# A change to a kernel

A Trainium2 kernel in raw Bass. Each change is traced through the code before it is run; then its result is given, and at the end why.

## The inputs

From the reference program:

~~~python
kernel_name = 'mk_seq_postln_d1_jaxref_r4_1d5d1b'
~~~

The reference program's inputs, by name, type and shape:

~~~text
L0_attn_hidden_states: float32 [4, 512, 512]
L0_attn_Wq: float32 [512, 1024]
L0_attn_Wk: float32 [512, 1024]
L0_attn_Wv: float32 [512, 2048]
L0_attn_Wg: float32 [512, 2048]
L0_attn_Ws: float32 [512, 1024]
L0_attn_Wo: float32 [2048, 512]
L0_attn_g_norm_weight: float32 [128]
L0_ffn_U: float32 [8, 512, 64]
L0_ffn_V: float32 [8, 64, 512]
L0_ffn_W1: float32 [512, 512]
L0_ffn_b1: float32 [512]
L0_ffn_W2: float32 [512, 8]
L0_ffn_b2: float32 [8]
~~~

## The kernel

This version passes the check below. Parts that the changes do not touch are left out, as marked.

~~~python
from contextlib import ExitStack
import concourse.bass as bass
from concourse import mybir
from concourse.alu_op_type import AluOpType as ALU
ACT = mybir.ActivationFunctionType
F32 = mybir.dt.float32
F32R = mybir.dt.float32r
AX_X = mybir.AxisListType.X
P = 128
BANK = 512
B, T, D = 4, 512, 512
H, DK, DV, M = 16, 64, 128, 64
# ... lines 13 to 15 left out
KT = D // P
PAIRS = H // 2
CH = T // P
CELLS = PAIRS * B
VW = 2 * DV
NT = B * CH
KR = K_EXP * R_EXP
class Cell:
    def __init__(self, j, b):
        self.j, self.b = j, b
    def shifted(self, by):
        return Cell(self.j, self.b + by)
    @property
    def batch(self):
        return self.b % B
# ... lines 31 to 52 stand in the diff
        def sb(name, shape, dt=F32):
            return ctx.enter_context(nc.sbuf_tensor(name, shape, dt))
        def sem(name):
            return ctx.enter_context(nc.semaphore(name))
        self.acc = sb("acc", [P, NT, D])
        self.ident = sb("ident", [P, P])
        self.minus_half = sb("minus_half", [P, 2 * CH])
# ... lines 60 to 66 left out
        self.prep_turned, self.prep_hi, self.prep_lo = sem("prep_turned"), sem("prep_hi"), sem("prep_lo")
# ... lines 68 to 105 left out
    def prep_high(self, act, n, bank_):
        act.wait_ge(self.prep_turned, n + 1)
        self.nc.scalar.activation(self.prep_part(n, 0), bank_[:], ACT.Copy).then_inc(self.prep_hi, 1)
# ... lines 109 to 144 left out
    def x_turn(self, pe, g, kt, bank_):
        pe.wait_ge(self.x1_done, (g + 1) * CH)
        for t in range(CH):
            last = self.nc.tensor.transpose(bank_[:, t * P:(t + 1) * P], self.tile(g, t)[:, kt * P:(kt + 1) * P],
                                            self.ident[:])
        last.then_inc(self.x_turned, 1)
# ... lines 151 to 159 left out
        car = Carried(nc, whole)
# ... lines 161 to 185 left out
def attention(nc, whole, car, x, Wq, Wk, Wv, Wg, Ws, Wo, g_norm, U, V, W1, b1, W2, b2):
    acc, ident, minus_half = car.acc, car.ident, car.minus_half
    ctx = ExitStack()
    with ctx:
        def sb(name, shape, dt=F32):
            return ctx.enter_context(nc.sbuf_tensor(name, shape, dt))
        def bank(name):
            return whole.enter_context(nc.psum_tensor(name, [P, BANK], F32))
        def sem(name):
            return whole.enter_context(nc.semaphore(name))
# ... lines 196 to 206 left out
        e_t = sb("e_t", [P, 2, T])
        rz_t = sb("rz_t", [P, T])
        k_t = sb("k_t", [P, T])
        e_tok = sb("e_tok", [P, CH, 4, M])
        k_tok = sb("k_tok", [P, CH - 1, P])
        rz_tok = sb("rz_tok", [P, CH, P])
        hk = sb("hk", [P, CH - 1, P])
        hv = sb("hv", [P, CH - 1, DV])
        pz_t = sb("pz_t", [P, T])
        ws_t = sb("ws_t", [P, CH, 2, P])
        ok = sb("ok", [P, CH, 2, M])
        pz = sb("pz", [P, CH, 2, M])
        v_tok = sb("v_tok", [P, CH, VW])
        gate = sb("gate", [P, CH, VW])
# ... lines 221 to 236 stand in the diff
        esq = sb("esq", [P, 2 * CH])
        osq = sb("osq", [P, 2 * CH])
        ovar = sb("ovar", [P, 2 * CH])
        orstd = sb("orstd", [P, 2 * CH])
        PB = [bank("p0"), bank("p1")]
        TB = [bank("t0"), bank("t1")]
        SB = [bank("s0"), bank("s1")]
# ... lines 244 to 251 stand in the diff
        gn_in = sem("gn_in")
        w_hi_done = sem("w_hi_done")
        w_lo_done = sem("w_lo_done")
        wo_hi_done = sem("wo_hi_done")
        wo_lo_done = sem("wo_lo_done")
# ... lines 257 to 261 left out
        xt_lo_done = sem("xt_lo_done")
        s_proj, q_proj, k_proj, vg_proj = sem("s_proj"), sem("q_proj"), sem("k_proj"), sem("vg_proj")
        e_turned, k_turned, rz_turned = sem("e_turned"), sem("k_turned"), sem("rz_turned")
        y_turned, pz_turned = sem("y_turned"), sem("pz_turned")
        scores = sem("scores")
        hk_summed, ok_summed, hv_summed = sem("hk_summed"), sem("ok_summed"), sem("hv_summed")
        weights, values, rows = sem("weights"), sem("values"), sem("rows")
        s_clipped, e_done, z_done, rz_done = sem("s_clipped"), sem("e_done"), sem("z_done"), sem("rz_done")
        q_done, k_done, v_done, th_done, gate_done = (
            sem("q_done"), sem("k_done"), sem("v_done"), sem("th_done"), sem("gate_done"))
        e_tok_done, k_tok_done, rz_tok_done = sem("e_tok_done"), sem("k_tok_done"), sem("rz_tok_done")
        scores_masked, weights_masked = sem("scores_masked"), sem("weights_masked")
        hk_kept, hv_kept = sem("hk_kept"), sem("hv_kept")
        ok_scaled, top_done, ok_less_top, exp_done = (
            sem("ok_scaled"), sem("top_done"), sem("ok_less_top"), sem("exp_done"))
        pz_done, esum_done, esq_done = sem("pz_done"), sem("esum_done"), sem("esq_done")
        pz_t_done = sem("pz_t_done")
        e_tok_hi_done, e_tok_lo_done = sem("e_tok_hi_done"), sem("e_tok_lo_done")
        v_hi_done, v_lo_done = sem("v_hi_done"), sem("v_lo_done")
        osq_done, ovar_done, orstd_done = sem("osq_done"), sem("ovar_done"), sem("orstd_done")
        y_done, yt_hi_done, yt_lo_done = sem("y_done"), sem("yt_hi_done"), sem("yt_lo_done")
        added = sem("added")
        def tokens(c):
            return slice(c * P, (c + 1) * P)
# ... lines 286 to 305 left out
        def name_of(i):
            return "sqk" if i < 3 else "vg" if i < 7 else "wo"
        def part(i, which):
            if i < 3:
                return (wsqk_hi, wsqk_lo)[which][:, i, :, :].rearrange("p k n -> p (k n)")
# ... lines 311 to 317 stand in the diff
            return cell.j is None and cell.b == 0
        def sync_part(sp):
            xv = x.rearrange("b (n p) d -> b p n d", p=P)
            for c in range(CH):
                sp.dma_start(acc[:, c, :], xv[0, :, c, :]).then_inc(x0_in[c], 16)
# ... lines 323 to 325 left out
            for b in range(1, B - 1):
                sp.dma_start(acc[:, b * CH:(b + 1) * CH, :], xv[b]).then_inc(x_in[b], 16)
# ... lines 328 to 346 left out
            sp.wait_ge(vg_proj, CH * (CELLS - B + 2))
# ... lines 348 to 352 left out
            sp.dma_start(car.b2_row[:], b2.partition_broadcast(P)).then_inc(car.small_in, 16)
        def split_low(pool, J, i):
# ... lines 355 to 361 stand in the diff
            if last:
                car.norm1_rstd(pool, 0)
# ... lines 364 to 367 left out
            for c in range(CH - 1):
                pool.wait_ge(v_hi_done, cell.count(CH - 1, c + 1))
                nc.gpsimd.tensor_tensor(v_lo[:, c, :], v_tok[:, c, :], v_hi[:, c, :].bitcast(F32),
                                        ALU.subtract).then_inc(v_lo_done, 1)
            if J is not None:
                for i in range(3, 7):
                    split_low(pool, J, i)
# ... lines 375 to 382 stand in the diff
                                    pattern=[[-1, P]], channel_multiplier=1).then_inc(const_done, 1)
            nc.gpsimd.affine_select(out=causal[:], in_=causal[:], compare_op=ALU.is_ge, fill=0.0, base=0,
                                    pattern=[[1, P]], channel_multiplier=-1).then_inc(const_done, 1)
            nc.gpsimd.memset(minus_half[:], -0.5).then_inc(const_done, 1)
# ... lines 387 to 393 left out
        def split_high(act, J, i, release):
            wait_landed(act, J, i)
            if release is not None:
                act.wait_ge(*release)
            if i < 7:
                nc.scalar.activation(part(i, 0), raw[:, i % 3, :], ACT.Copy).then_inc(w_hi_done, 1)
            else:
                nc.scalar.activation(part(i, 0), raw[:, i % 3, :], ACT.Copy,
                                     scale=gn[:, 1:2]).then_inc(wo_hi_done, 1)
# ... lines 403 to 406 left out
        def queries_scalar(act, m):
            bk, _ = p_turn(m.shifted(-1), "q")
            ps = PB[bk]
            act.wait_ge(q_proj, m.count(1, 1))
            scale = float(DK) ** -0.5
            nc.scalar.activation(q_t[:], ps[:], ACT.Copy, scale=scale).then_inc(q_done, 1)
        def keys_scalar(act, m):
            bk, _ = p_turn(m.shifted(-1), "k")
            act.wait_ge(k_proj, m.count(1, 1))
            nc.scalar.activation(k_t[:], PB[bk][:], ACT.Copy).then_inc(k_done, 1)
        def values_scalar(act, cell, c):
            bk, _ = p_turn(cell, f"vg{c}")
            act.wait_ge(vg_proj, cell.count(CH, c + 1))
            nc.scalar.activation(v_tok[:, c, :], PB[bk][:, 0:VW], ACT.Copy).then_inc(v_done, 1)
            if c >= 2 or not first(cell):
                act.wait_ge(gate_done, cell.count(CH, c - 1))
            nc.scalar.activation(th[:, c % 2, :], PB[bk][:, VW:2 * VW], ACT.Tanh,
                                 scale=0.5).then_inc(th_done, 1)
        def values_high(act, cell, c):
            act.wait_ge(v_done, cell.count(CH, c + 1))
            nc.scalar.activation(v_hi[:, c, :], v_tok[:, c, :], ACT.Copy).then_inc(v_hi_done, 1)
# ... lines 428 to 505 stand in the diff
                    g = b * KT + kt
                    act.wait_ge(xt_turned, g + 1)
                    nc.scalar.activation(xt_hi[b][:, kt, :], XTB[g % 4][:], ACT.Copy).then_inc(xt_hi_done, 1)
            split_high(act, 0, 0, None)
            x_high(0)
            split_high(act, 0, 1, None)
            split_high(act, 0, 2, None)
            slots_scalar(act, Cell(None, 0))
# ... lines 514 to 524 stand in the diff
            act.wait_ge(gn_half, 1)
            for i in (7, 8):
                split_high(act, 0, i, None)
# ... lines 528 to 534 stand in the diff
            dve.wait_ge(s_proj, m.count(1, 1))
            nc.vector.tensor_scalar(e_t[:, m.b % 2, :], PB[bk][:], -CLAMP, CLAMP, ALU.max,
                                    ALU.min).then_inc(s_clipped, 1)
        def sums_vector(dve, m):
            dve.wait_ge(e_done, m.count(1, 1))
            e = e_t[:, m.b % 2, :]
            nc.vector.tensor_tensor_scan(rz_t[:], e, e, 0.0, ALU.add, ALU.bypass).then_inc(z_done, 1)
# ... lines 542 to 544 left out
        def scores_kept(dve, m, h):
            bk, _ = p_turn(m.shifted(-1), f"a{h}")
            dve.wait_ge(scores, m.count(2, h + 1))
            nc.vector.tensor_tensor(
                ws_t[:, :, h, :], PB[bk][:].rearrange("p (c t) -> p c t", c=CH),
                causal[:].rearrange("p (a t) -> p a t", a=1).broadcast_to([P, CH, P]),
                ALU.mult).then_inc(scores_masked, 1)
        def weights_kept(dve, cell, h):
            dve.wait_ge(weights, cell.count(2, h + 1))
            nc.vector.tensor_tensor(
                ww_t[:, :, h, :], SB[h][:].rearrange("p (c t) -> p c t", c=CH),
                causal[:].rearrange("p (a t) -> p a t", a=1).broadcast_to([P, CH, P]),
                ALU.mult).then_inc(weights_masked, 1)
        def gate_vector(dve, cell, c):
            bk, _ = p_turn(cell, f"vg{c}")
            dve.wait_ge(th_done, cell.count(CH, c + 1))
            if c == 0 and not first(cell):
                dve.wait_ge(y_done, cell.count(2 * CH, 0))
            nc.vector.scalar_tensor_tensor(out=gate[:, c, :], in0=th[:, c % 2, :], scalar=1.0,
                                           in1=PB[bk][:, VW:2 * VW], op0=ALU.add,
                                           op1=ALU.mult).then_inc(gate_done, 1)
        def y_vector(dve, prev):
            dve.wait_ge(orstd_done, prev.count(1, 1))
            dve.wait_ge(gate_done, prev.count(CH, CH))
            for c in range(CH):
                for h in range(2):
                    g = c * 2 + h
                    nc.vector.scalar_tensor_tensor(
# ... lines 573 to 592 stand in the diff
                if J == 0:
                    dve.wait_ge(gn_half, 1)
                dve.wait_ge(wo_hi_done, J * 2 + (i - 6))
# ... lines 596 to 605 stand in the diff
                    rows_own = slice(h * M, (h + 1) * M)
# ... lines 607 to 650 stand in the diff
                if c == 0 and cell.b == CELLS - 2:
                    dve.wait_ge(added, CH * (CELLS - B + 1))
                    car.norm1_stats(dve, 0)
# ... lines 654 to 685 stand in the diff
            nc.vector.memset(own[:], 0.0).then_inc(own_done, 1)
# ... lines 687 to 689 left out
            nc.vector.memset(own[0:M, 0, :], 1.0).then_inc(own_done, 1)
            nc.vector.memset(own[M:P, 1, :], 1.0).then_inc(own_done, 1)
            def x_low(b):
                for kt in range(KT):
                    g = b * KT + kt
                    dve.wait_ge(xt_hi_done, g + 1)
                    nc.vector.tensor_tensor(xt_lo[b][:, kt, :], XTB[g % 4][:], xt_hi[b][:, kt, :].bitcast(F32),
                                            ALU.subtract).then_inc(xt_lo_done, 1)
# ... lines 698 to 705 left out
            scores_kept(dve, m, 0)
            scores_kept(dve, m, 1)
            inverse_vector(dve, m)
# ... lines 709 to 725 stand in the diff
                nc.tensor.matmul(out_, lh, rh, start=(k == 0), stop=False)
                nc.tensor.matmul(out_, lh, rl, start=False, stop=False)
                last = nc.tensor.matmul(out_, ll, rh, start=False, stop=(k == n - 1))
            return last if done is None else last.then_inc(done, 1)
        def feature_proj(pe, m, i, done, turning=False):
            bk, before = p_turn(m.shifted(-1), "sqk"[i])
            wait_read(pe, p_read, before)
# ... lines 733 to 754 left out
        def token_proj(pe, cell, c):
            bk, before = p_turn(cell, f"vg{c}")
            wait_read(pe, p_read, before)
            if c == 0 and first(cell):
                pe.wait_ge(w_lo_done, 7)
            if c == 0 and cell.batch == 0 and not first(cell):
                pe.wait_ge(w_lo_done, (cell.b // B) * 7 + 7)
            t = tokens(c)
            b = cell.batch
            split_product(PB[bk][:], [((xt_hi[b][:, kt, t], xt_lo[b][:, kt, t]),
                                       (wvg_hi[:, kt, :], wvg_lo[:, kt, :])) for kt in range(KT)], vg_proj)
        def turned(bank_, blocks, done):
# ... lines 767 to 783 stand in the diff
            for c in range(CH):
                t = tokens(c)
                for h, own_rows in enumerate((slice(0, DK), slice(DK, P))):
                    mm = nc.tensor.matmul(banks[h][:, t], keys[own_rows, t], queries[own_rows, t],
                                          start=(c == 0), stop=True, skip_group_check=True)
                    if c == CH - 1:
                        mm.then_inc(done, 1)
        def scores_ahead(pe, m):
# ... lines 792 to 827 stand in the diff
                nc.tensor.matmul(o.rearrange("p (h m) -> p h m", h=2), ws_t[:, c, 0, :], e_tok[:, c, 1:4:2, :],
                                 start=(c == 0), stop=False)
                mm = nc.tensor.matmul(o.rearrange("p (h m) -> p h m", h=2), ws_t[:, c, 1, :], e_tok[:, c, 0:3:2, :],
# ... lines 831 to 841 stand in the diff
                    pe.wait_ge(hv_kept, cell.count(CH - 1, c))
                else:
                    pe.wait_ge(e_tok_lo_done, cell.count(1, 1))
                    pe.wait_ge(hk_kept, cell.count(CH - 1, CH - 1))
                parts = ((e_tok_hi, v_hi), (e_tok_hi, v_lo), (e_tok_lo, v_hi))
                for i, (e_part, v_part) in enumerate(parts):
                    mm = nc.tensor.matmul(XB[:, P:P + VW], e_part[:, c, :], v_part[:, c, :],
                                          start=(c == 0 and i == 0), stop=True, skip_group_check=True)
# ... lines 850 to 859 stand in the diff
            token_proj(pe, cell, 3)
# ... lines 861 to 896 stand in the diff
                for _ in range(n):
                    nc.tensor.transpose(TB[1][:, 0:P], ident[:], ident[:])
            m = Cell(None, 0)
            keep_warm(8)
            for c in range(CH):
                pe.wait_ge(x0_in[c], 16)
                for kt in range(KT):
                    mm = nc.tensor.transpose(XTB[kt][:, tokens(c)], acc[:, c, kt * P:(kt + 1) * P], ident[:])
                    if c == CH - 1:
                        mm.then_inc(xt_turned, 1)
            keep_warm(8)
            feature_proj(pe, m, 0, s_proj, turning=True)
            for b in range(1, B):
                pe.wait_ge(x_in[b], 16)
                for kt in range(KT):
                    g = b * KT + kt
                    if g >= 4:
                        pe.wait_ge(xt_lo_done, g - 3)
# ... lines 915 to 944 stand in the diff
        stage.sync, stage.gpsimd, stage.scalar, stage.vector, stage.tensor = (
# ... lines 946 to 952 left out
def experts(nc, whole, car, att, out):
    G = B
    acc, ident, tile = car.acc, car.ident, car.tile
    (w1_hi, w1_lo), (vt_hi, vt_lo), (ut_hi, ut_lo), (x1t_hi, x1t_lo) = car.w1, car.vt, car.ut, car.x1t
    ctx = ExitStack()
    with ctx:
        def sb(name, shape, dt=F32):
            return ctx.enter_context(nc.sbuf_tensor(name, shape, dt))
        def sem(name):
            return whole.enter_context(nc.semaphore(name))
# ... lines 963 to 972 left out
        AB, XT, WT, PREP = att.hidden_banks, att.turn_banks, att.weight_banks, att.prep_banks
        LB = WT[1]
# ... lines 975 to 983 left out
        rows, added = sem("f_rows"), sem("f_added")
# ... lines 985 to 1138 left out
            def tokens(t):
                return slice(t * P, (t + 1) * P)
# ... lines 1141 to 1238 left out
~~~

## The check

Each version is built for the chip and then run in the instruction-level simulator with its race detector on. The run must end, and the outputs must be finite and agree with the reference within bounds. A version can fail by a data race, a semaphore race, a deadlock, NaN or inf, wrong values, a read of memory that it has not written, or a refusal by the build. The simulator fills memory that was never written with NaN and refuses most reads of bytes that still belong to an earlier tile.

## Change 1, to the kernel above

~~~diff
--- before.py
+++ after.py
@@ -31,22 +31,34 @@
     def count(self, per_cell, k=0):
         fixed = per_cell * self.b + k
         return fixed if self.j is None else self.j * (per_cell * B) + fixed
-P_USES = ["vg0", "vg1", "wo0", "wo1", "wo2", "wo3", "vg2", "vg3", "s", "q", "k", "a0", "a1"]
-AHEAD = ("s", "q", "k", "a0", "a1")
+ROWS = ["wo0", "wo1", "wo2", "wo3"]
+P_USES = ["vg0", "vg1"] + ROWS + ["vg2", "vg3", "s", "k", "q", "a0", "a1"]
+LAST_USES = ["vg0", "vg1"] + ROWS + ["vg2", "xo0", "xo1", "xo2", "xo3", "vg3"]
+AHEAD = ("s", "k", "q", "a0", "a1")
 def p_turn(cell, use):
     def order(number):
-        if number == 0:
-            return [u for u in P_USES if u[:2] != "wo"]
+        if number < 2:
+            return [u for u in P_USES if u not in ROWS]
         if number == CELLS:
-            return [u for u in P_USES if u[:2] == "wo"]
+            return ROWS
         if number == CELLS - 1:
-            return [u for u in P_USES if u not in AHEAD]
+            return LAST_USES
         return P_USES
     line = [(-1, u) for u in AHEAD]
     line += [(n, u) for n in range(cell.b + 1) for u in order(n)]
     at = line.index((cell.b, use))
     n, before = line[at - 2] if at >= 2 else (None, None)
     return at % 2, None if n is None else (cell.shifted(n - cell.b), before)
+def rows_turn(of):
+    if of.b < CELLS - 2:
+        return of.shifted(2), "wo"
+    if of.b == CELLS - 2:
+        return of.shifted(1), "xo"
+    return of.shifted(1), "wo"
+def rows_of(turn, use):
+    if use[:2] == "xo" or turn.b == CELLS:
+        return turn.shifted(-1)
+    return turn.shifted(-2)
 class Carried:
     def __init__(self, nc, ctx):
         self.nc = nc
@@ -221,16 +233,15 @@
         th = sb("th", [P, 2, VW])
         e_tok_hi = sb("e_tok_hi", [P, CH - 1, P], F32R)
         e_tok_lo = sb("e_tok_lo", [P, CH - 1, P], F32R)
-        with ExitStack() as early:
-            v_hi = early.enter_context(nc.sbuf_tensor("v_hi", [P, CH - 1, VW], F32R))
-            v_lo = early.enter_context(nc.sbuf_tensor("v_lo", [P, CH - 1, VW], F32R))
+        v_hi = sb("v_hi", [P, CH - 1, VW], F32R)
+        v_lo = sb("v_lo", [P, CH - 1, VW], F32R)
         y = sb("y", [P, CH, 2, DV])
         ww_t = sb("ww_t", [P, CH, 2, P])
         q_t = sb("q_t", [P, T])
         yt_hi = sb("yt_hi", [P, 2, 2, 2, P], F32R)
         yt_lo = sb("yt_lo", [P, 2, 2, 2, P], F32R)
         causal = sb("causal", [P, P])
-        own = sb("own", [P, 2, DV])
+        own = sb("own", [P, 2, M])
         gn = sb("gn", [P, 2])
         top = sb("top", [P, 2 * CH])
         esum = sb("esum", [P, 2 * CH])
@@ -244,8 +255,10 @@
         OB = bank("o")
         XB = bank("xb")
         XTB = [SB[1], SB[0], OB, XB]
-        E_BANK, K_BANK, RZ_BANK, Y_BANK, PZ_BANK = TB[0], SB[1], TB[0], (TB[1], TB[0]), TB[1]
+        E_BANK, K_BANK, RZ_BANK, SLOT_BANK, PZ_BANK = TB[0], XB, TB[0], TB[0], TB[1]
         O_BANK = (OB, TB[1])
+        def y_bank(of, half):
+            return (TB[1], TB[0])[half] if of.b == CELLS - 1 else SB[half]
         x_in = [None] + [sem(f"x_in{b}") for b in range(1, B)]
         x0_in = [sem(f"x0_in{c}") for c in range(CH)]
         raw_in = [sem(f"raw_in{i}") for i in range(3)]
@@ -311,7 +324,7 @@
             if i < 7:
                 return (wvg_hi, wvg_lo)[which][:, i - 3, :]
             return (wo_hi, wo_lo)[which][:, i - 7, :]
-        bank_v0, bank_v1 = [PB[p_turn(Cell(None, CELLS - 1), use)[0]] for use in ("vg2", "vg3")]
+        bank_v0, bank_v1 = [PB[p_turn(Cell(None, CELLS - 1), use)[0]] for use in ("xo3", "vg3")]
         PREP = [SB[0], SB[1], SB[0], SB[1], bank_v0, bank_v1, TB[0], TB[1]]
         X1 = [bank_v0, TB[0], XB, bank_v1]
         def first(cell):
@@ -355,7 +368,12 @@
             pool.wait_ge(w_hi_done, J * 7 + (i + 1))
             nc.gpsimd.tensor_tensor(part(i, 1), raw[:, i % 3, :], part(i, 0).bitcast(F32),
                                     ALU.subtract).then_inc(w_lo_done, 1)
+        def power_gpsimd(pool, m):
+            pool.wait_ge(ovar_done, m.count(1, 1))
+            nc.gpsimd.tensor_tensor(orstd[:], ovar[:], minus_half[:], ALU.pow).then_inc(orstd_done, 1)
         def cell_gpsimd(pool, cell, J=None, last=False):
+            if not first(cell):
+                power_gpsimd(pool, cell.shifted(-1))
             if J is not None:
                 for i in range(3):
                     split_low(pool, J, i)
@@ -375,8 +393,8 @@
             if cell.b == CELLS - 2:
                 for kt in range(KT):
                     car.w1_low(pool, kt)
-            pool.wait_ge(ovar_done, cell.count(1, 1))
-            nc.gpsimd.tensor_tensor(orstd[:], ovar[:], minus_half[:], ALU.pow).then_inc(orstd_done, 1)
+            if last:
+                power_gpsimd(pool, cell)
         def gpsimd_part(pool):
             pool.wait_ge(own_done, 2)
             nc.gpsimd.affine_select(out=ident[:], in_=ident[:], compare_op=ALU.not_equal, fill=1.0, base=0,
@@ -428,78 +446,92 @@
         def slots_high(act):
             nc.scalar.activation(e_tok_hi[:].rearrange("p c (h m) -> p c h m", h=2), e_tok[:, 0:CH - 1, 1:3, :],
                                  ACT.Copy).then_inc(e_tok_hi_done, 1)
-        def y_high(act, cell, half):
-            prev = cell.shifted(-1)
-            act.wait_ge(y_turned, prev.count(2, half + 1))
-            nc.scalar.activation(yt_hi[:, half, :, :, :].rearrange("p c h t -> p (c h t)"), Y_BANK[half][:],
+        def y_high(act, of, half):
+            act.wait_ge(y_turned, of.count(2, half + 1))
+            nc.scalar.activation(yt_hi[:, half, :, :, :].rearrange("p c h t -> p (c h t)"), y_bank(of, half)[:],
                                  ACT.Copy).then_inc(yt_hi_done, 1)
+        def weights_scalar(act, m):
+            act.wait_ge(pz_turned, m.count(1, 1))
+            nc.scalar.activation(pz_t[:], PZ_BANK[:], ACT.Copy).then_inc(pz_t_done, 1)
+        def squares_scalar(act, m):
+            for h in range(2):
+                act.wait_ge(values, m.count(2, h + 1))
+                for c in range(CH):
+                    g = c * 2 + h
+                    nc.scalar.activation(y[:, c, h, :], O_BANK[h][:, c * DV:(c + 1) * DV],
+                                         ACT.Square, accum_out=osq[:, g:g + 1]).then_inc(osq_done, 1)
         def cell_scalar(act, cell, J=None, wo_J=None, last=False):
             nxt = cell.shifted(1)
+            if not first(cell):
+                weights_scalar(act, cell.shifted(-1))
             act.wait_ge(e_turned, cell.count(1, 1))
             nc.scalar.activation(e_tok[:, :, 1:3, :], E_BANK[:].rearrange("p (c h m) -> p c h m", c=CH, h=2),
                                  ACT.Copy).then_inc(e_tok_done, 1)
+            if not first(cell):
+                queries_scalar(act, cell)
             act.wait_ge(k_turned, cell.count(1, 1))
             nc.scalar.activation(k_tok[:].rearrange("p c n -> p (c n)"), K_BANK[:, 0:(CH - 1) * P],
                                  ACT.Copy).then_inc(k_tok_done, 1)
+            if first(cell):
+                values_scalar(act, cell, 0)
+                act.wait_ge(e_tok_done, 1)
+                slots_high(act)
+                values_high(act, cell, 0)
+                values_scalar(act, cell, 1)
+                values_high(act, cell, 1)
+            act.wait_ge(rz_turned, cell.count(1, 1))
+            nc.scalar.activation(rz_tok[:].rearrange("p c n -> p (c n)"), RZ_BANK[:], ACT.Copy).then_inc(rz_tok_done, 1)
+            if cell.b >= 2:
+                y_high(act, cell.shifted(-2), 0)
+                y_high(act, cell.shifted(-2), 1)
+            if not first(cell):
+                squares_scalar(act, cell.shifted(-1))
             if J is not None:
                 for i, used in ((0, s_proj), (1, q_proj), (2, k_proj)):
                     split_high(act, J, i, (used, J * B))
-            values_scalar(act, cell, 0)
-            if first(cell):
-                act.wait_ge(e_tok_done, 1)
+            if not first(cell):
+                act.wait_ge(e_tok_done, cell.count(1, 1))
                 slots_high(act)
+                values_scalar(act, cell, 0)
                 values_high(act, cell, 0)
-            values_scalar(act, cell, 1)
-            act.wait_ge(rz_turned, cell.count(1, 1))
-            nc.scalar.activation(rz_tok[:].rearrange("p c n -> p (c n)"), RZ_BANK[:], ACT.Copy).then_inc(rz_tok_done, 1)
-            if not first(cell):
-                y_high(act, cell, 0)
-                y_high(act, cell, 1)
-            if not first(cell):
-                act.wait_ge(ok_summed, cell.count(1, 1))
-                slots_high(act)
-                values_high(act, cell, 0)
-            values_high(act, cell, 1)
             act.wait_ge(ok_less_top, cell.count(1, 1))
             flat = ok[:].rearrange("p c h m -> p (c h m)")
             nc.scalar.activation(flat, flat, ACT.Exp).then_inc(exp_done, 1)
+            if not first(cell):
+                values_scalar(act, cell, 1)
+                values_high(act, cell, 1)
             if last:
-                car.prep_high(act, 0, PREP[0])
-                car.prep_high(act, 1, PREP[1])
+                y_high(act, cell.shifted(-1), 0)
+                y_high(act, cell.shifted(-1), 1)
             if cell.b == CELLS - 2:
                 for kt in range(KT):
                     car.w1_high(act, kt)
                 car.w2_high(act)
             values_scalar(act, cell, 2)
             values_high(act, cell, 2)
-            act.wait_ge(pz_turned, cell.count(1, 1))
-            nc.scalar.activation(pz_t[:], PZ_BANK[:], ACT.Copy).then_inc(pz_t_done, 1)
             if last:
+                car.prep_high(act, 0, PREP[0])
+                car.prep_high(act, 1, PREP[1])
+                weights_scalar(act, cell)
                 car.prep_high(act, 2, PREP[2])
                 car.prep_high(act, 3, PREP[3])
             values_scalar(act, cell, 3)
             if J is not None:
                 for i in range(3, 6):
                     split_high(act, J, i, (vg_proj, J * (B * CH)))
+            if wo_J is not None:
+                for i in (7, 8):
+                    split_high(act, wo_J, i, (rows, wo_J * (B * CH)))
             if not last:
                 slots_scalar(act, nxt)
-                queries_scalar(act, nxt)
             if J is not None:
                 split_high(act, J, 6, (vg_proj, J * (B * CH)))
             if not last:
                 keys_scalar(act, nxt)
-            if wo_J is not None:
-                for i in (7, 8):
-                    split_high(act, wo_J, i, (rows, wo_J * (B * CH)))
             if last:
                 for kt in range(KT):
                     car.x_high(act, 0, kt, X1[kt])
-            for h in range(2):
-                act.wait_ge(values, cell.count(2, h + 1))
-                for c in range(CH):
-                    g = c * 2 + h
-                    nc.scalar.activation(y[:, c, h, :], O_BANK[h][:, c * DV:(c + 1) * DV],
-                                         ACT.Square, accum_out=osq[:, g:g + 1]).then_inc(osq_done, 1)
+                squares_scalar(act, cell)
         def scalar_part(act):
             def x_high(b):
                 for kt in range(KT):
@@ -514,11 +546,11 @@
             split_high(act, 0, 3, None)
             x_high(1)
             split_high(act, 0, 4, None)
-            queries_scalar(act, Cell(None, 0))
+            keys_scalar(act, Cell(None, 0))
             split_high(act, 0, 5, None)
             x_high(2)
             split_high(act, 0, 6, None)
-            keys_scalar(act, Cell(None, 0))
+            queries_scalar(act, Cell(None, 0))
             x_high(3)
             act.wait_ge(gn_in, 16)
             nc.scalar.activation(gn[:, 1:2], gn[:, 0:1], ACT.Copy, scale=0.5).then_inc(gn_half, 1)
@@ -528,7 +560,7 @@
             cell_scalar(act, Cell(None, 0))
             for n in range(1, CELLS - 1):
                 cell_scalar(act, Cell(None, n), (n + 1) // B if n % B == B - 1 else None,
-                            n // B if n % B == 0 else None)
+                            n // B if n > B and n % B == 1 else None)
             cell_scalar(act, Cell(None, CELLS - 1), last=True)
         def slots_vector(dve, m):
             bk, _ = p_turn(m.shifted(-1), "s")
@@ -573,20 +605,19 @@
                         out=y[:, c, h, :], in0=O_BANK[h][:, c * DV:(c + 1) * DV],
                         scalar=orstd[:, g:g + 1], in1=gate[:, c, h * DV:(h + 1) * DV],
                         op0=ALU.mult, op1=ALU.mult).then_inc(y_done, 1)
-        def y_low(dve, cell, half):
-            prev = cell.shifted(-1)
-            dve.wait_ge(yt_hi_done, prev.count(2, half + 1))
-            nc.vector.tensor_tensor(yt_lo[:, half, :, :, :].rearrange("p c h t -> p (c h t)"), Y_BANK[half][:],
+        def y_low(dve, of, half):
+            dve.wait_ge(yt_hi_done, of.count(2, half + 1))
+            nc.vector.tensor_tensor(yt_lo[:, half, :, :, :].rearrange("p c h t -> p (c h t)"), y_bank(of, half)[:],
                                     yt_hi[:, half, :, :, :].rearrange("p c h t -> p (c h t)").bitcast(F32),
                                     ALU.subtract).then_inc(yt_lo_done, 1)
         def kept(dve, cell, c, summed, done, dst, src, rows_own):
             dve.wait_ge(summed, cell.count(CH - 1, c + 1))
             nc.vector.tensor_tensor(dst, src, rows_own, ALU.mult).then_inc(done, 1)
-        def add_rows(dve, cell, c):
-            prev = cell.shifted(-1)
-            bk, _ = p_turn(cell, f"wo{c}")
-            a = acc[:, prev.batch * CH + c, :]
-            dve.wait_ge(rows, prev.count(CH, c + 1))
+        def add_rows(dve, of, c):
+            turn, use = rows_turn(of)
+            bk, _ = p_turn(turn, f"{use}{c}")
+            a = acc[:, of.batch * CH + c, :]
+            dve.wait_ge(rows, of.count(CH, c + 1))
             nc.vector.tensor_tensor(a, PB[bk][:], a, ALU.add).then_inc(added, 1)
         def low_rows(dve, J):
             for i in (7, 8):
@@ -596,10 +627,14 @@
                 nc.vector.scalar_tensor_tensor(out=part(i, 1), in0=raw[:, i % 3, :], scalar=gn[:, 1:2],
                                                in1=part(i, 0).bitcast(F32), op0=ALU.mult,
                                                op1=ALU.subtract).then_inc(wo_lo_done, 1)
+        def variance_vector(dve, m):
+            dve.wait_ge(osq_done, m.count(2 * CH, 2 * CH))
+            dve.wait_ge(esq_done, m.count(1, 1))
+            nc.vector.scalar_tensor_tensor(out=ovar[:], in0=osq[:], scalar=1.0 / DV, in1=esq[:], op0=ALU.mult,
+                                           op1=ALU.add).then_inc(ovar_done, 1)
         def cell_vector(dve, cell, wo_J=None, last=False):
-            nxt = cell.shifted(1)
-            if not first(cell):
-                y_vector(dve, cell.shifted(-1))
+            nxt, prev, done_rows = cell.shifted(1), cell.shifted(-1), cell.shifted(-2)
+            with_rows = cell.b >= 2
             def keep_values(c):
                 dve.wait_ge(hv_summed, cell.count(CH - 1, c + 1))
                 for h in range(2):
@@ -607,44 +642,61 @@
                     copied = nc.vector.tensor_copy(hv[rows_own, c, :], XB[rows_own, P + h * DV:P + (h + 1) * DV])
                 copied.then_inc(hv_kept, 1)
             def keep_keys(c):
-                kept(dve, cell, c, hk_summed, hk_kept, hk[:, c, :], XB[:, 0:P], own[:, :, 0:M])
-            gate_vector(dve, cell, 0)
-            keep_keys(0)
-            keep_keys(1)
-            gate_vector(dve, cell, 1)
-            keep_keys(2)
-            if not first(cell):
-                y_low(dve, cell, 0)
-                y_low(dve, cell, 1)
+                kept(dve, cell, c, hk_summed, hk_kept, hk[:, c, :], XB[:, 0:P], own[:])
+            if first(cell):
+                gate_vector(dve, cell, 0)
+                keep_keys(0)
+                keep_keys(1)
+                gate_vector(dve, cell, 1)
+                keep_keys(2)
+            else:
+                weights_kept(dve, prev, 0)
+                weights_kept(dve, prev, 1)
+                scores_kept(dve, cell, 0)
+                keep_keys(0)
+                scores_kept(dve, cell, 1)
+                if with_rows:
+                    y_low(dve, done_rows, 0)
+                keep_keys(1)
+                if with_rows:
+                    y_low(dve, done_rows, 1)
+                keep_keys(2)
+                variance_vector(dve, prev)
+                y_vector(dve, prev)
             flat = ok[:].rearrange("p c h m -> p (c h m)")
             groups = ok[:].rearrange("p c h m -> p (c h) m")
             dve.wait_ge(ok_summed, cell.count(1, 1))
             dve.wait_ge(rz_tok_done, cell.count(1, 1))
-            nc.vector.tensor_tensor(flat, OB[:], rz_tok[:].rearrange("p c n -> p (c n)"),
+            nc.vector.tensor_tensor(flat, SLOT_BANK[:], rz_tok[:].rearrange("p c n -> p (c n)"),
                                     ALU.mult).then_inc(ok_scaled, 1)
             dve.wait_ge(ok_scaled, cell.count(1, 1))
             nc.vector.tensor_reduce(top[:], groups, AX_X, ALU.max).then_inc(top_done, 1)
             if not first(cell):
-                add_rows(dve, cell, 0)
+                gate_vector(dve, cell, 0)
             dve.wait_ge(top_done, cell.count(1, 1))
             nc.vector.tensor_tensor(groups, groups,
                                     top[:].rearrange("p (g a) -> p g a", a=1).broadcast_to([P, 2 * CH, M]),
                                     ALU.subtract).then_inc(ok_less_top, 1)
-            if not first(cell):
-                add_rows(dve, cell, 1)
+            if first(cell):
+                keep_values(0)
             else:
-                keep_values(0)
+                gate_vector(dve, cell, 1)
             dve.wait_ge(exp_done, cell.count(1, 1))
             nc.vector.tensor_tensor(pz[:].rearrange("p c h m -> p (c h m)"), flat,
                                     rz_tok[:].rearrange("p c n -> p (c n)"), ALU.mult).then_inc(pz_done, 1)
-            if not first(cell):
-                add_rows(dve, cell, 2)
+            if with_rows:
+                add_rows(dve, done_rows, 0)
+                add_rows(dve, done_rows, 1)
             nc.vector.tensor_reduce(esum[:], groups, AX_X, ALU.add).then_inc(esum_done, 1)
             dve.wait_ge(esum_done, cell.count(1, 1))
             nc.vector.scalar_tensor_tensor(out=esq[:], in0=esum[:], scalar=EPS, in1=esum[:], op0=ALU.mult,
                                            op1=ALU.mult).then_inc(esq_done, 1)
-            if not first(cell):
-                add_rows(dve, cell, 3)
+            if with_rows:
+                add_rows(dve, done_rows, 2)
+                add_rows(dve, done_rows, 3)
+            if last:
+                y_low(dve, prev, 0)
+                y_low(dve, prev, 1)
             for c in range(CH - 1):
                 if c > 0 or not first(cell):
                     keep_values(c)
@@ -654,32 +706,30 @@
                 if c == 2 and cell.b == CELLS - 2:
                     car.w2_low(dve)
                 if c == 0 and last:
+                    gate_vector(dve, cell, 2)
+                    for i in range(CH):
+                        add_rows(dve, prev, i)
                     car.prep_low(dve, 0, PREP[0])
                     car.prep_low(dve, 1, PREP[1])
                 if c == 1 and last:
                     car.norm1_apply(dve, 0)
                     car.prep_low(dve, 2, PREP[2])
                     car.prep_low(dve, 3, PREP[3])
-                if c < 2:
+                    gate_vector(dve, cell, 3)
+                if c < 2 and not last:
                     gate_vector(dve, cell, c + 2)
             if not last:
                 slots_vector(dve, nxt)
                 sums_vector(dve, nxt)
                 inverse_vector(dve, nxt)
-            weights_kept(dve, cell, 0)
-            weights_kept(dve, cell, 1)
-            if last:
+            else:
+                weights_kept(dve, cell, 0)
+                weights_kept(dve, cell, 1)
                 for kt in range(KT):
                     car.x_low(dve, 0, kt, X1[kt])
-            if not last:
-                scores_kept(dve, nxt, 0)
-                scores_kept(dve, nxt, 1)
+                variance_vector(dve, cell)
             if wo_J is not None:
                 low_rows(dve, wo_J)
-            dve.wait_ge(osq_done, cell.count(2 * CH, 2 * CH))
-            dve.wait_ge(esq_done, cell.count(1, 1))
-            nc.vector.scalar_tensor_tensor(out=ovar[:], in0=osq[:], scalar=1.0 / DV, in1=esq[:], op0=ALU.mult,
-                                           op1=ALU.add).then_inc(ovar_done, 1)
         def vector_part(dve):
             nc.vector.memset(ident[:], 0.0).then_inc(own_done, 1)
             nc.vector.memset(causal[:], 1.0).then_inc(own_done, 1)
@@ -709,17 +759,19 @@
             dve.wait_ge(own_done, 6)
             cell_vector(dve, m, 0)
             for n in range(1, CELLS):
-                cell_vector(dve, Cell(None, n), n // B if n % B == 0 else None, last=n == CELLS - 1)
+                cell_vector(dve, Cell(None, n), n // B if n > B and n % B == 1 else None, last=n == CELLS - 1)
         p_read = {"s": (s_clipped, 1, 2), "q": (q_done, 1, 2), "k": (k_done, 1, 2),
                   "a0": (scores_masked, 2, 3), "a1": (scores_masked, 2, 4)}
         for c in range(CH):
             p_read[f"vg{c}"] = (gate_done, CH, c + 1)
-            p_read[f"wo{c}"] = (added, CH, c + 1 - CH)
         def wait_read(pe, read, before):
             if before is not None:
                 its_cell, use = before
-                done, per_cell, k = read[use]
-                pe.wait_ge(done, its_cell.count(per_cell, k))
+                if use[1:2] == "o":
+                    pe.wait_ge(added, rows_of(its_cell, use).count(CH, int(use[2]) + 1))
+                else:
+                    done, per_cell, k = read[use]
+                    pe.wait_ge(done, its_cell.count(per_cell, k))
         def split_product(out_, terms, done=None):
             n = len(terms)
             for k, ((lh, ll), (rh, rl)) in enumerate(terms):
@@ -767,17 +819,17 @@
             for i, blk in enumerate(blocks):
                 last = nc.tensor.transpose(bank_[:, i * P:(i + 1) * P], blk, ident[:])
             last.then_inc(done, 1)
-        def turned_y(pe, cell, half):
-            pe.wait_ge(y_done, cell.count(2 * CH, 0))
-            turned(Y_BANK[half], [y[:, c, h, :] for c in (2 * half, 2 * half + 1) for h in range(2)], y_turned)
-        def output_rows(pe, cell, c):
-            prev = cell.shifted(-1)
-            bk, before = p_turn(cell, f"wo{c}")
+        def turned_y(pe, of, half):
+            pe.wait_ge(y_done, of.count(2 * CH, 2 * CH))
+            turned(y_bank(of, half), [y[:, c, h, :] for c in (2 * half, 2 * half + 1) for h in range(2)], y_turned)
+        def output_rows(pe, of, c):
+            turn, use = rows_turn(of)
+            bk, before = p_turn(turn, f"{use}{c}")
             wait_read(pe, p_read, before)
-            pe.wait_ge(yt_lo_done, prev.count(2, c // 2 + 1))
+            pe.wait_ge(yt_lo_done, of.count(2, c // 2 + 1))
             if c == 0:
-                if prev.batch == 0:
-                    pe.wait_ge(wo_lo_done, (prev.b // B) * 2 + 2)
+                if of.batch == 0:
+                    pe.wait_ge(wo_lo_done, (of.b // B) * 2 + 2)
             split_product(PB[bk][:], [((yt_hi[:, c // 2, c % 2, h, :], yt_lo[:, c // 2, c % 2, h, :]),
                                        (wo_hi[:, h, :], wo_lo[:, h, :])) for h in range(2)], rows)
         def head_blocks(banks, keys, queries, done):
@@ -792,36 +844,75 @@
             pe.wait_ge(q_done, m.count(1, 1))
             pe.wait_ge(k_done, m.count(1, 1))
             head_blocks([PB[p_turn(m.shifted(-1), use)[0]] for use in ("a0", "a1")], k_t, q_t, scores)
+        def turned_shares(pe, m):
+            pe.wait_ge(pz_done, m.count(1, 1))
+            turned(PZ_BANK, [pz[:, c, :, :].rearrange("p h m -> p (h m)") for c in range(CH)], pz_turned)
+        def slot_weights(pe, m):
+            pe.wait_ge(pz_t_done, m.count(1, 1))
+            head_blocks(SB, e_t[:, m.b % 2, :], pz_t, weights)
+        def carried_values(pe, m):
+            pe.wait_ge(hv_kept, m.count(CH - 1, CH - 1))
+            for c in range(1, CH):
+                for h in range(2):
+                    rows_own = slice(h * M, (h + 1) * M)
+                    nc.tensor.matmul(O_BANK[h][:, c * DV:(c + 1) * DV], pz_t[rows_own, tokens(c)],
+                                     hv[rows_own, c - 1, :], start=(c == 1), stop=True, skip_group_check=True)
+        def own_values(pe, m, h):
+            pe.wait_ge(v_done, m.count(CH, CH))
+            pe.wait_ge(weights_masked, m.count(2, 2))
+            for c in range(CH):
+                mm = nc.tensor.matmul(O_BANK[h][:, c * DV:(c + 1) * DV], ww_t[:, c, h, :],
+                                      v_tok[:, c, h * DV:(h + 1) * DV],
+                                      start=False, stop=True, skip_group_check=True)
+            mm.then_inc(values, 1)
         def cell_tensor(pe, cell, last=False):
-            nxt = cell.shifted(1)
+            nxt, prev, done_rows = cell.shifted(1), cell.shifted(-1), cell.shifted(-2)
+            with_rows = cell.b >= 2
             e = e_t[:, cell.b % 2, :]
-            pe.wait_ge(e_done, cell.count(1, 1))
-            turned(E_BANK, [e[:, tokens(c)] for c in range(CH)], e_turned)
-            if first(cell):
-                pe.wait_ge(xt_lo_done, B * KT)
-            turned(K_BANK, [k_t[:, tokens(c)] for c in range(CH - 1)], k_turned)
             def running_keys(c):
                 if c > 0:
                     pe.wait_ge(hk_kept, cell.count(CH - 1, c))
                 nc.tensor.matmul(XB[:, 0:P], k_tok[:, c, :], e_tok[:, c, 1:3, :].rearrange("p h m -> p (h m)"),
                                  start=(c == 0), stop=True, skip_group_check=True).then_inc(hk_summed, 1)
-            token_proj(pe, cell, 0)
+            if not first(cell):
+                if with_rows:
+                    pe.wait_ge(y_done, done_rows.count(2 * CH, 2 * CH))
+                turned_shares(pe, prev)
+            pe.wait_ge(e_done, cell.count(1, 1))
+            turned(E_BANK, [e[:, tokens(c)] for c in range(CH)], e_turned)
+            if first(cell):
+                pe.wait_ge(xt_lo_done, B * KT)
+            else:
+                pe.wait_ge(hv_kept, cell.count(CH - 1, 0))
+            pe.wait_ge(k_done, cell.count(1, 1))
+            turned(K_BANK, [k_t[:, tokens(c)] for c in range(CH - 1)], k_turned)
+            if first(cell):
+                token_proj(pe, cell, 0)
+            else:
+                slot_weights(pe, prev)
+                scores_ahead(pe, cell)
+                carried_values(pe, prev)
             pe.wait_ge(e_tok_done, cell.count(1, 1))
             pe.wait_ge(k_tok_done, cell.count(1, 1))
             running_keys(0)
-            token_proj(pe, cell, 1)
-            running_keys(1)
+            if first(cell):
+                token_proj(pe, cell, 1)
+                running_keys(1)
             pe.wait_ge(rz_done, cell.count(1, 1))
             turned(RZ_BANK, [rz_t[:, tokens(c)] for c in range(CH)], rz_turned)
+            if with_rows:
+                pe.wait_ge(weights_masked, prev.count(2, 2))
+                turned_y(pe, done_rows, 0)
+                turned_y(pe, done_rows, 1)
             if not first(cell):
-                turned_y(pe, cell, 0)
+                own_values(pe, prev, 0)
+                running_keys(1)
+                own_values(pe, prev, 1)
             running_keys(2)
             pe.wait_ge(scores_masked, cell.count(2, 2))
+            pe.wait_ge(rz_tok_done, cell.count(1, 1))
             for c in range(CH):
-                if c == 2 and not first(cell):
-                    pe.wait_ge(rz_tok_done, cell.count(1, 1))
-                    turned_y(pe, cell, 1)
-                o = OB[:, c * P:(c + 1) * P]
+                o = SLOT_BANK[:, c * P:(c + 1) * P]
                 if c > 0:
                     pe.wait_ge(hk_kept, cell.count(CH - 1, c))
                     nc.tensor.matmul(o, q_t[:, tokens(c)], hk[:, c - 1, :], start=True, stop=False)
@@ -831,11 +922,14 @@
                                       start=False, stop=True)
             mm.then_inc(ok_summed, 1)
             if not first(cell):
+                token_proj(pe, cell, 0)
+                token_proj(pe, cell, 1)
+            if with_rows:
                 for c in range(CH):
-                    output_rows(pe, cell, c)
+                    output_rows(pe, done_rows, c)
             if last:
-                car.prep_turn(pe, 0, PREP[0])
-                car.prep_turn(pe, 1, PREP[1])
+                turned_y(pe, prev, 0)
+                turned_y(pe, prev, 1)
             def running_values(c):
                 pe.wait_ge(v_lo_done, cell.count(CH - 1, c + 1))
                 if c > 0:
@@ -850,10 +944,14 @@
                 mm.then_inc(hv_summed, 1)
             running_values(0)
             token_proj(pe, cell, 2)
+            if last:
+                for c in range(CH):
+                    output_rows(pe, prev, c)
+                car.prep_turn(pe, 0, PREP[0])
+                car.prep_turn(pe, 1, PREP[1])
             running_values(1)
-            pe.wait_ge(pz_done, cell.count(1, 1))
-            turned(PZ_BANK, [pz[:, c, :, :].rearrange("p h m -> p (h m)") for c in range(CH)], pz_turned)
             if last:
+                turned_shares(pe, cell)
                 for n in (2, 3):
                     pe.wait_ge(car.prep_lo, n - 1)
                     car.prep_turn(pe, n, PREP[n])
@@ -861,36 +959,20 @@
             running_values(2)
             if not last:
                 feature_proj(pe, nxt, 0, s_proj)
+                feature_proj(pe, nxt, 2, k_proj)
                 feature_proj(pe, nxt, 1, q_proj)
-                feature_proj(pe, nxt, 2, k_proj)
-            else:
-                pe.wait_ge(car.prep_lo, KT)
-            pe.wait_ge(pz_t_done, cell.count(1, 1))
-            pe.wait_ge(k_tok_done, cell.count(1, 1))
-            head_blocks(SB, e, pz_t, weights)
-            pe.wait_ge(hv_kept, cell.count(CH - 1, CH - 1))
-            for c in range(1, CH):
-                for h in range(2):
-                    rows_own = slice(h * M, (h + 1) * M)
-                    nc.tensor.matmul(O_BANK[h][:, c * DV:(c + 1) * DV], pz_t[rows_own, tokens(c)],
-                                     hv[rows_own, c - 1, :], start=(c == 1), stop=True, skip_group_check=True)
-            if not last:
-                scores_ahead(pe, nxt)
-            else:
-                for kt in range(KT):
-                    if kt == 0:
-                        pe.wait_ge(gate_done, cell.count(CH, CH - 1))
-                    if kt == KT - 1:
-                        pe.wait_ge(gate_done, cell.count(CH, CH))
-                    car.x_turn(pe, 0, kt, X1[kt])
-            pe.wait_ge(v_done, cell.count(CH, CH))
-            pe.wait_ge(weights_masked, cell.count(2, 2))
-            for h in range(2):
-                for c in range(CH):
-                    mm = nc.tensor.matmul(O_BANK[h][:, c * DV:(c + 1) * DV], ww_t[:, c, h, :],
-                                          v_tok[:, c, h * DV:(h + 1) * DV],
-                                          start=False, stop=True, skip_group_check=True)
-                mm.then_inc(values, 1)
+                return
+            pe.wait_ge(car.prep_lo, KT)
+            slot_weights(pe, cell)
+            carried_values(pe, cell)
+            for kt in range(KT):
+                if kt == 0:
+                    pe.wait_ge(added, cell.count(CH, 0))
+                if kt == KT - 1:
+                    pe.wait_ge(gate_done, cell.count(CH, CH))
+                car.x_turn(pe, 0, kt, X1[kt])
+            own_values(pe, cell, 0)
+            own_values(pe, cell, 1)
         def tensor_part(pe):
             pe.wait_ge(const_done, 1)
             def keep_warm(n):
@@ -915,30 +997,32 @@
                     for c in range(CH):
                         mm = nc.tensor.transpose(XTB[g % 4][:, tokens(c)], acc[:, b * CH + c, kt * P:(kt + 1) * P], ident[:])
                     mm.then_inc(xt_turned, 1)
-                if b < 3:
-                    feature_proj(pe, m, b, (s_proj, q_proj, k_proj)[b])
+                if b == 1:
+                    feature_proj(pe, m, 2, k_proj)
+                if b == 2:
+                    feature_proj(pe, m, 1, q_proj)
             scores_ahead(pe, m)
             cell_tensor(pe, m)
             for b in range(1, CELLS):
                 cell_tensor(pe, Cell(None, b), last=b == CELLS - 1)
         def tail_turns(pe):
-            turned_y(pe, Cell(None, CELLS), 0)
-            turned_y(pe, Cell(None, CELLS), 1)
+            turned_y(pe, Cell(None, CELLS - 1), 0)
+            turned_y(pe, Cell(None, CELLS - 1), 1)
         def tail_rows(pe):
             pe.wait_ge(car.prep_lo, 6)
             for c in range(CH):
-                output_rows(pe, Cell(None, CELLS), c)
+                output_rows(pe, Cell(None, CELLS - 1), c)
         def tail_turns_high(act):
-            y_high(act, Cell(None, CELLS), 0)
-            y_high(act, Cell(None, CELLS), 1)
+            y_high(act, Cell(None, CELLS - 1), 0)
+            y_high(act, Cell(None, CELLS - 1), 1)
         def tail_outputs(dve):
             y_vector(dve, Cell(None, CELLS - 1))
         def tail_turns_low(dve):
-            y_low(dve, Cell(None, CELLS), 0)
-            y_low(dve, Cell(None, CELLS), 1)
+            y_low(dve, Cell(None, CELLS - 1), 0)
+            y_low(dve, Cell(None, CELLS - 1), 1)
         def tail_sums(dve):
             for c in range(CH):
-                add_rows(dve, Cell(None, CELLS), c)
+                add_rows(dve, Cell(None, CELLS - 1), c)
         def wait_tail_sums(pe):
             pe.wait_ge(added, CH * CELLS)
         stage = Stage()
~~~

### Trace

1. Hunks in order.
- `P_USES`, `LAST_USES`, `rows_turn`, `rows_of`: the turn order of the two PB banks.
- `v_hi`, `v_lo` become ordinary tensors; `own` shrinks to [P,2,M].
- `K_BANK` is XB, `SLOT_BANK` is TB[0], `y_bank` is SB or TB.
- `bank_v0` follows "xo3".
- `power_gpsimd`: moves to the next cell; touches ovar, orstd.
- Scalar: shares, queries, squares and y_high move a cell on; wo splits move from n%4==0 to n%4==1.
- Vector: weights_kept, scores_kept, variance and y_vector move a cell on; rows move two cells on.
- `wait_read`: row uses wait on `added`.
- Tensor: `turned_shares`, `slot_weights`, `carried_values` and `own_values` move a cell on.
- Start: k is projected before q. Tail: `Cell(None, CELLS - 1)`.

2. PB order. CELLS = 32. Does PE issue follow the list? Middle cell n: `scores_ahead` (a0, a1 of turn n-1), vg0, vg1, wo0..3, vg2, vg3, s, k, q. That is the list. Turns 0 and 1 have no rows, matching `with_rows = cell.b >= 2`. Turn 31 issues vg0 vg1 wo0..3 vg2 xo0..3 vg3, as in `LAST_USES`. Turn 32 issues ROWS. `scores_ahead` has no `wait_read`, but a0 follows k and a1 follows q, and it waits on `k_done` and `q_done`. Closed.

3. Row waits. wo2 in cell n follows wo0, so PE waits `added` at 4(n-2)+1, which `add_rows(dve, done_rows, 0)` meets. In turn 31, wo maps to cell 29 and xo to cell 30. xo0 follows wo3 (added 120), xo1 follows vg2 (`gate_done` 127), and DVE runs `gate_vector(cell, 2)` before the xo adds. vg3 follows xo2 (added 123). wo0 of turn 32 follows xo3 (124). `use[1:2] == "o"` selects only the row names. Closed.

4. `v_hi` and `v_lo`. They formerly left the stack before `y` was allocated, so `y` and `ww_t` could share those bytes. Now `y` lives across the next cell's `values_high`; sharing would be fatal, and separate tensors remove it. Growth is 6144 - 512 = 5632 bytes per partition; other tensors are left out, so the total cannot be formed. `own[:]` has the shape of the old `own[:, :, 0:M]`, and its two memsets still fit. Open only as to space.

5. TB[0]: E, RZ, slot sums. E of cell n: are slot sums of n-1 read? `turned_shares` first waits `pz_done` n, and pz follows `ok_scaled` on DVE. RZ follows `e_tok_done`. Slot sums follow `pe.wait_ge(rz_tok_done, cell.count(1, 1))`. Closed.

6. XB. K transposes wait `hv_kept` 3n, so the values of n-1 have been read; in cell 0, `xt_lo_done` 16. `running_keys(0)` waits `k_tok_done` and starts with start=True, which clears the bank's bits. `running_values(0)` clears them again, after the slot loop waited for all three `hk_kept`. Closed.

7. SB. `slot_weights(prev)` in cell n overwrites y of n-3. The rows of n-3, issued in cell n-1, waited `yt_lo_done` for both halves, and y_low follows `yt_hi_done`. `turned_y` of n-2 waits `weights_masked` 2n. In cell 1 the earlier data are the x turns, covered by `xt_lo_done`. Closed.

8. OB and TB[1]. Cell n≥2 first waits `y_done` 8(n-1), the end of `y_vector(n-2)`. PZ goes to TB[1]; `slot_weights` waits `pz_t_done` before `carried_values` writes there. start=(c == 1) clears the bank's bits, so c=2 and 3 overwrite, and block 0 is overwritten by `own_values` with start=False. The two heads' row tiles go to different banks. The Trainium skill, PSUM page, gives this bit behaviour and warns of row tiles sharing one bank. Closed.

9. Can squares destroy y of n-2 before it is turned? `squares_scalar(n-1)` writes y after ACT waited `y_turned` of n-2 for both halves. `y_vector(n-1)` waits orstd, from ovar, from all osq. In cell 31, y of 30 is turned, y_high waits for it, and `squares_scalar(cell)` comes at the end. Closed.

10. Other lifetimes. e_t slot (n-1)%2 is refilled by `slots_vector(n+1)`, after `s_proj` n+2, which PE issues after `slot_weights(n-1)`; the TensorE page says matmuls complete in program order. v_tok of n-1: ACT passes `values` for both heads before `values_scalar(cell, 0)`. hv of n-1 is read before `running_values(0)` of n can raise `hv_summed`. pz_t is rewritten only after the later `pz_turned`. gate is rewritten after y_vector on DVE, with `y_done` 8n waited. osq of n-1 is read before y_done(n-1), which gates the values of n. e_tok_hi is rewritten after `e_turned` n, later on PE than its readers. Closed.

11. Deadlock, middle cell. PE: shares, E, K, weights, scores, carried, key 0, RZ, y turns, own 0, key 1, own 1, key 2, slots. ACT: pz_t, e_tok, q, k_tok, rz, y_high, squares. q needs `q_proj` of the previous cell's tail, so `scores_ahead` is fed. DVE: weights masks, score 0, key 0, score 1, y_low 0, key 1, y_low 1, key 2, variance, y. y turns need weight masks only; own 0 needs no y_low. Pool starts with `power_gpsimd(n-1)`, fed by variance, which needs nothing of pool's cell n. Then ok_less_top, exp, values 1, gate 1, and wo1 is released. No cycle.

12. Cells 0 and 1. Start: s, k, q; q reuses s's bank and waits `s_clipped` 1. PE issues the turns of each batch before its projection, so `x_high` is not starved. The waits inside `feature_proj` are left out. Cell 0 keeps the old order with a `k_done` wait added. Cell 1 has no rows, and TB[1] and OB have no earlier readers outstanding. Closed on the printed lines.

13. Wo weights. Cell 5: J=1, ACT waits `rows` 16, met by cell 3's rows in cell 5. The first use is cell 4's rows in cell 6, waiting `wo_lo_done` 4. Last J=7 at n=29, used in cell 30. J splits fall at n%4==3, so raw items keep their order 0..8. The raw loads are left out; the `vg_proj` 120 wait on sync precedes lines not printed.

14. Cell 31. PREP[0], PREP[1] overwrite SB after xo rows waited `yt_lo_done` of 30. `turned_shares(cell)` follows `y_done` 248. ACT: values 2, prep 0, 1, pz_t, prep 2, 3, values 3; PE: vg2, xo, prep 0, 1, values 1, shares, prep 2, 3, vg3; DVE: gate 2, xo adds, prep_low 0, 1, norm, prep_low 2, 3, gate 3. These agree. `x_turn` 0 waits added 124, so the xo3 bank has been read; 3 waits gate 128. norm1_stats in cell 30 wants added 116 = cells 0..28, and cell 28's rows are added earlier in that cell. Closed.

15. Tail. Half 0 of y 31 takes TB[1], half 1 TB[0]; `y_done` 256 follows DVE's x_low and y_vector. Rows wait `prep_lo` 6 and `yt_lo_done` 64, and `added` ends at 128. Closed.

16. Weighing. No fault was found on the printed lines. The riskiest new access is squares writing y while an older y is pending; `act.wait_ge(y_turned, of.count(2, half + 1))` closes it. Residual risk: 5.5 KiB more SBUF and the unprinted sync loads. The version should pass.

Verdict before the run: it passes the check (chance of passing: 77 in 100).

### Result

The version passed the check. It also gave the right result on a Trainium2 chip.

## Why change 1 passed

A near version failed with a data race:

~~~text
PsumBankConflict: PSUM bank conflict (core 0): PE WRITE(s0) and the earlier DVE READ(s0) both use PSUM bank 4, partitions 0-31, and nothing orders them: the earlier instruction is DVE instruction #88 and engine PE is only synchronized with DVE instructions through #87.
Prior Instruction I-3087 : DVE TensorTensor wait:S[weights]>=3 out=[dt.float32@ww_t_set:[[1024, 128], [256, 4], [1, 128]]] in=[dt.float32@s0_set:[[512, 128], [1, 512]], dt.float32@causal_set:[[128, 128], [0, 4], [1, 128]]] op=AluOpType.mult  update:S[weights_masked]++1
[cut]
~~~

From that version to this one:

~~~diff
--- before.py
+++ after.py
@@ -902,4 +902,5 @@
             turned(RZ_BANK, [rz_t[:, tokens(c)] for c in range(CH)], rz_turned)
             if with_rows:
+                pe.wait_ge(weights_masked, prev.count(2, 2))
                 turned_y(pe, done_rows, 0)
                 turned_y(pe, done_rows, 1)
~~~

The easiest place to break was the bank pair s0 and s1 (`SB`). The slot weights were there already; the change adds the turned outputs, through `return (TB[1], TB[0])[half] if of.b == CELLS - 1 else SB[half]`. In cell n PE writes the weights of cell n-1, DVE reads them in `weights_kept(dve, prev, 0)`, and then PE writes the turned y of cell n-2 over them.

The line that keeps this right is `pe.wait_ge(weights_masked, prev.count(2, 2))`, a wait for 2n. The near version differs only by its absence. Its message names a DVE read of s0 that waits `weights` at 3 and raises `weights_masked`: head 0 of cell 1. The PE write is likely `turned_y(pe, done_rows, 0)` in cell 2. The waits there stop short of that read: `rz_done` is raised before it, and `y_done` 8 concerns cell 0. The message agrees, with PE ordered only through #87. In the passing version the wait for 4 covers both heads.

The deciding rule comes from the message: two engines on one bank and quadrant need an order. The PSUM page of the Trainium skill states the same hazard for a TensorE write against a VectorE read.

The trace in hindsight. Step 7 decided it: "`turned_y` of n-2 waits `weights_masked` 2n", and prev.count(2, 2) at prev = n-1 gives 2n. That is the line the near version lacked.

Step 1 is false on two moves: `y_vector(dve, prev)` already ran in the next cell before the change and only comes later in it, and the rows move one cell on, not two, so that they now run two cells after their own. Step 4, "its two memsets", is a miscount: three printed memsets write `own`, and all of them fit.

Step 11, "y turns need weight masks only", is false: `turned_y` also waits `y_done`, at 8(n-1), already met at the head of the cell, so no cycle follows. Step 12, "Cell 0 keeps the old order with a `k_done` wait added", is false: PE also gains the `rz_tok_done` wait before the slot sums, ACT now runs `values_high(act, cell, 1)` before the `rz_tok` copy, and the shares, weights and values of cell 0 move to cell 1. Step 15, "Rows wait `prep_lo` 6 and `yt_lo_done` 64", is false for rows 0 and 1, which wait 63; rows 2 and 3 wait 64.

Step 16 named the y squares as riskiest; step 9's closing of them holds. Step 4 left space open, step 12 the `feature_proj` waits and step 13 the raw loads, all for left-out lines; the pass settles these for this version.

To carry over. When a change moves a second product into a PSUM bank that another engine still reads in the same cell, find the wait that orders the new TensorE write after that cell's last read. A wait on an earlier instruction of the reading engine is not enough.
